# A change to a kernel

A Trainium2 kernel in Tile for eight cores. Each change is traced through the code before it is run; then its result is given, and at the end why.

## The inputs

From the reference program:

~~~python
kernel_name = 'mk_adj_preln_d1_adj_r2_38cd06'
_drawn_inputs = setup_float32
def setup_float32(seed: int=0):
    np.random.seed(seed)
    _w = jnp.asarray
    def _rec_inputs():
        import jax
        import jax.numpy as jnp
        _gk = jax.random.key(0)
        x = 7.22e-05 + 1 * jax.random.normal(jax.random.fold_in(_gk, 1), (128, 128, 512), jnp.float32)
        _a = jax.random.bernoulli(jax.random.fold_in(_gk, 2), 0.03125, (128, 128, 128))
        _a = jnp.logical_or(_a, jnp.swapaxes(_a, -1, -2))
        _a = jnp.logical_or(_a, jnp.eye(128, dtype=bool))
        _af = _a.astype(jnp.float32)
        _af = _af * jax.random.uniform(jax.random.fold_in(_gk, 3), (128, 128, 128), jnp.float32, 0.05, 4.42607)
        adj = _af
        return (x, adj)
    x, adj = _rec_inputs()
    def _L0_gnn_setup():
        import jax, jax.numpy as jnp
        import numpy as np
        NUM_HEADS = 16
        key = jax.random.key(0)
        ks = jax.random.split(key, 7)
        B, N, D = (16, 256, 512)
        return {'x': jax.random.normal(ks[0], (B, N, D), dtype=jnp.float32), 'spatial_encoding': jax.random.normal(ks[1], (B, N, N), dtype=jnp.float32), 'edge_encoding': jax.random.normal(ks[2], (B, N, N), dtype=jnp.float32), 'Wq': jax.random.normal(ks[3], (D, D), dtype=jnp.float32) * D ** (-0.5), 'Wk': jax.random.normal(ks[4], (D, D), dtype=jnp.float32) * D ** (-0.5), 'Wv': jax.random.normal(ks[5], (D, D), dtype=jnp.float32) * D ** (-0.5), 'Wo': jax.random.normal(ks[6], (D, D), dtype=jnp.float32) * D ** (-0.5)}
    _L0_gnn_all = _L0_gnn_setup()
    _L0_gnn_in = {k: v for k, v in _L0_gnn_all.items() if k in ('Wq', 'Wk', 'Wv', 'Wo')}
    del _L0_gnn_all
    return {'x': x, 'adj': adj, 'L0_gnn_Wq': _L0_gnn_in['Wq'], 'L0_gnn_Wk': _L0_gnn_in['Wk'], 'L0_gnn_Wv': _L0_gnn_in['Wv'], 'L0_gnn_Wo': _L0_gnn_in['Wo']}
def setup_float32(seed=0):
    import zlib
    import numpy as np
    out = dict(_drawn_inputs(seed))
    spreads = {}
    factors = {'L0_gnn_Wq': 2.917, 'L0_gnn_Wk': 2.876}
    for name, (base, spread) in spreads.items():
        noise = np.random.default_rng([zlib.crc32(name.encode()), seed]).standard_normal(out[name].shape)
        drawn = base * np.exp(spread * noise) if base else spread * noise
        out[name] = jnp.asarray(drawn.astype(out[name].dtype))
    for name, factor in factors.items():
        out[name] = (out[name] * factor).astype(out[name].dtype)
    return out
def setup_inputs():
    return {k: jnp.asarray(v).astype(jnp.bfloat16) for k, v in setup_float32(0).items()}
~~~

## The kernel

This version passes the check below.

~~~python
import concourse.bass as bass
import concourse.tile as tile
from concourse import mybir
from concourse.libnrt import PhysicalAddress, get_dma_mask_from_physical, logical_to_physical_core_id
from concourse.masks import make_identity
BF = mybir.dt.bfloat16
F32 = mybir.dt.float32
ALU = mybir.AluOpType
ACT = mybir.ActivationFunctionType
AX = mybir.AxisListType
ENG = mybir.EngineType
NB = 16
GB = 4
D = 512
CH = 2
ND = 8
NCH = NB // CH
SCALE = D ** -0.5
EPS = 1e-5
def input_shard_spec():
    ax = ("core_a", "core_b", "hbm")
    return {"x": (ax, None, None), "adj": (ax, None, None)}
def rank0_route(arm):
    rank = arm.logical % 8
    dst_phys = logical_to_physical_core_id(arm.logical - rank, arm.node_id_4)
    pa = PhysicalAddress.from_phys(dst_phys, node_id=arm.node_id_4)
    mask = get_dma_mask_from_physical(arm.pa.phys, dst_phys)
    return rank, pa, mask
def inbound(arm):
    total = 0
    base = arm.logical - arm.logical % 8
    for r in range(1, 8):
        src = logical_to_physical_core_id(base + r, arm.node_id_4)
        total += bin(get_dma_mask_from_physical(src, arm.pa.phys)).count("1")
    return total
def kernel(tc: tile.TileContext, ins: dict, outs: list) -> None:
    nc = tc.nc
    x, adj, out = ins["x"], ins["adj"], outs[0]
    W = [ins["L0_gnn_Wq"], ins["L0_gnn_Wk"], ins["L0_gnn_Wv"], ins["L0_gnn_Wo"]]
    with (
        tc.sbuf_pool(name="const", bufs=1) as cp,
        tc.sbuf_pool(name="big", bufs=1) as bp,
        tc.sbuf_pool(name="work", bufs=2) as wp,
        tc.psum_pool(name="psc", bufs=1) as psc,
        tc.psum_pool(name="ppj", bufs=2) as ppj,
        tc.psum_pool(name="pav", bufs=1) as pav,
    ):
        recv = bp.tile([128, 7, NB - ND, D], BF, name="recv")
        rdram = nc.dram_tensor("rdram", [7, ND, 128, D], BF)
        x_sb = [bp.tile([128, GB, D], BF, name=f"x{g}") for g in range(NB // GB)]
        adjR = [bp.tile([128, GB, 4, 128], BF, name=f"adj{g}") for g in range(NB // GB)]
        y_sb = [bp.tile([128, CH, D], BF, name=f"y{c}") for c in range(NCH)]
        nc.scalar.preload_act_table_set("natural_log_exp_and_others")
        ident = cp.tile([128, 128], BF, name="ident")
        make_identity(nc, ident[:])
        red = cp.tile([128, 32], F32, name="red")
        nc.vector.tensor_reduce(red[:], ident[:].rearrange("p (r i) -> p i r", r=4), axis=AX.X, op=ALU.add)
        i2r = cp.tile([128, 32], BF, name="i2r")
        nc.vector.tensor_scalar(i2r[:], red[:], 2.0, None, op0=ALU.mult)
        ones = cp.tile([128, 32], BF, name="ones")
        nc.vector.memset(ones[:], 1.0)
        mhalf = cp.tile([128, 1], F32, name="mhalf")
        nc.vector.memset(mhalf[:], -0.5)
        def landing(r, c):
            lo = c * CH
            if lo < ND:
                return rdram[r - 1, lo:lo + CH].rearrange("b p d -> p b d")
            return recv[:, r - 1, lo - ND:lo - ND + CH]
        def load_x(g):
            nc.sync.dma_start(out=x_sb[g][:], in_=x[g * GB:(g + 1) * GB].rearrange("b p d -> p b d"))
        def load_adj(g):
            for r in range(4):
                for bb in range(GB):
                    nc.sync.dma_start(out=adjR[g][32 * r:32 * r + 32, bb], in_=adj[g * GB + bb].rearrange("(q j) k -> j q k", q=4))
        w_sb = []
        load_x(0)
        for i in range(4):
            t = wp.tile([128, 4, D], BF, name=f"w{i}", tag="w", bufs=2)
            nc.sync.dma_start(out=t[:], in_=W[i].rearrange("(o p) d -> p o d", p=128))
            w_sb.append(t)
        load_adj(0)
        for g in range(1, NB // GB):
            load_x(g)
            load_adj(g)
        wT = [cp.tile([128, 4, D], BF, name=f"wT{i}") for i in range(4)]
        def prep_w(i):
            t = wT[i]
            for ic in range(4):
                ps = ppj.tile([128, D], BF, name="wtp", tag="pj")
                for o in range(4):
                    nc.tensor.transpose(ps[:, o * 128:(o + 1) * 128], w_sb[i][:, o, ic * 128:(ic + 1) * 128], ident[:])
                if ic % 2:
                    nc.scalar.copy(t[:, ic], ps[:])
                else:
                    nc.vector.tensor_copy(t[:, ic], ps[:])
        wqT, wkT, wvT, woT = wT
        NG = NB // GB
        hTs, qTs, kTs, vs = {}, {}, {}, {}
        def ln_hT(g, bb):
            if bb == 0:
                hTs[g] = wp.tile([128, 4, GB * 128], BF, name="hT")
            xb = x_sb[g][:, bb]
            st = wp.tile([128, 6], F32, name="st", bufs=4)
            nc.vector.bn_stats(st[:], xb)
            mv = wp.tile([128, 2], F32, name="mv", bufs=4)
            nc.vector.bn_aggr(mv[:], st[:])
            ve = wp.tile([128, 1], F32, name="ve", bufs=4)
            nc.gpsimd.tensor_scalar(ve[:], mv[:, 1:2], EPS, None, op0=ALU.add)
            rs = wp.tile([128, 1], F32, name="rs", bufs=4)
            nc.gpsimd.tensor_tensor(rs[:], ve[:], mhalf[:], op=ALU.pow)
            hn = wp.tile([128, D], BF, name="hn", bufs=3)
            nc.vector.tensor_scalar(hn[:], xb, mv[:, 0:1], rs[:], op0=ALU.subtract, op1=ALU.mult)
            ps = ppj.tile([128, 4, 128], BF, name="hTp", tag="pj")
            for ic in range(4):
                nc.tensor.transpose(ps[:, ic], hn[:, ic * 128:(ic + 1) * 128], ident[:])
            nc.vector.tensor_scalar(hTs[g][:, :, bb * 128:(bb + 1) * 128], ps[:], 0.0, None, op0=ALU.max)
        def qk(g, o):
            if o == 0:
                qTs[g] = wp.tile([128, 4, GB * 128], BF, name="qT")
                kTs[g] = wp.tile([128, 4, GB * 128], BF, name="kT")
            for w, dst, sc in ((wqT, qTs[g], SCALE), (wkT, kTs[g], 1.0)):
                ps = ppj.tile([128, 512], F32, name="qkp", tag="pj")
                for ic in range(4):
                    nc.tensor.matmul(ps[:], w[:, ic, o * 128:(o + 1) * 128], hTs[g][:, ic], start=ic == 0, stop=ic == 3)
                nc.scalar.mul(dst[:, o], ps[:], sc)
        def vproj(g, bb):
            if bb == 0:
                vs[g] = wp.tile([128, GB, D], BF, name="v")
            ps = ppj.tile([128, 512], F32, name="vp", tag="pj")
            for ic in range(4):
                nc.tensor.matmul(ps[:], hTs[g][:, ic, bb * 128:(bb + 1) * 128], wvT[:, ic], start=ic == 0, stop=ic == 3)
            nc.vector.tensor_copy(vs[g][:, bb], ps[:])
        Ps = {}
        oTs = {}
        def scores(b):
            g, bb = divmod(b, GB)
            cs = slice(bb * 128, (bb + 1) * 128)
            qT, kT = qTs[g], kTs[g]
            T = psc.tile([128, 4, 4, 128], F32, name="T", tag="sc")
            for q in range(4):
                for r in range(4):
                    p = slice(32 * r, 32 * r + 32)
                    nc.tensor.matmul(T[:, r, :, 32 * q:32 * q + 32], adjR[g][p, bb, q], i2r[p, :].unsqueeze(1).to_broadcast([32, 4, 32]),
                                     start=q == 0, stop=False, tile_position=(32 * r, 0), skip_group_check=True)
            for o in range(4):
                for r in range(4):
                    p = slice(32 * r, 32 * r + 32)
                    nc.tensor.matmul(T[:, r, o], kT[p, o, cs], qT[p, o, cs], start=False, stop=o == 3,
                                     tile_position=(32 * r, 0), skip_group_check=True)
            P = wp.tile([128, 4, 4, 128], BF, name="P")
            for r in range(4):
                nc.scalar.activation(P[:, r], T[:, r], ACT.Exp)
            Ps[b] = P
        def av(b):
            g, bb = divmod(b, GB)
            P, v = Ps.pop(b), vs[g]
            O = pav.tile([128, 4, 128], F32, name="O", tag="O")
            Z = pav.tile([128, 4, 128], F32, name="Z", tag="Z")
            for r in range(4):
                nc.tensor.matmul(Z[32 * r:32 * r + 32], ones[:], P[:, r], start=True, stop=True, tile_position=(0, 32 * r))
            for o in range(4):
                for r in range(4):
                    h = 4 * o + r
                    nc.tensor.matmul(O[32 * r:32 * r + 32, o], v[:, bb, 32 * h:32 * h + 32], P[:, r, o], start=True, stop=True,
                                     tile_position=(0, 32 * r), skip_group_check=True)
            lz = wp.tile([128, 4, 128], F32, name="lz")
            nc.scalar.activation(lz[:], Z[:], ACT.Ln)
            rz = wp.tile([128, 4, 128], F32, name="rz")
            nc.scalar.activation(rz[:], lz[:], ACT.Exp, scale=-1.0)
            oT = wp.tile([128, 4, 128], BF, name="oT", bufs=3)
            nc.vector.tensor_tensor(oT[:], rz[:], O[:], op=ALU.mult)
            oTs[b] = oT
        def outproj(b):
            g, bb = divmod(b, GB)
            oT = oTs.pop(b)
            yp = ppj.tile([128, 512], F32, name="yp", tag="pj")
            for ic in range(4):
                nc.tensor.matmul(yp[:], oT[:, ic], woT[:, ic], start=ic == 0, stop=ic == 3)
            nc.vector.tensor_tensor(y_sb[b // CH][:, b % CH], yp[:], x_sb[g][:, bb], op=ALU.add)
        def send(cc, c):
            for arm in tc.SwitchCoreId([ENG.Pool, ENG.SP], n=128):
                rank, pa, mask = rank0_route(arm)
                if rank == 0:
                    cc.wait_entry_barrier(synchronizes=[])
                    nc.sync.dma_start(out=out[c * CH:(c + 1) * CH].rearrange("b p d -> p b d"), in_=y_sb[c][:])
                    cc.wait_inc(cc.sems[c], inbound(arm), acquire=[landing(r, c) for r in range(1, 8)])
                    for r in range(1, 8):
                        lo = r * NB + c * CH
                        nc.sync.dma_start(out=out[lo:lo + CH].rearrange("b p d -> p b d"), in_=landing(r, c))
                else:
                    cc.remote_dma(landing(rank, c), y_sb[c][:], remote_sem=cc.sems[c],
                                  pid=pa.pnc, routing_id=pa.rid, dma_engine_mask=mask)
        with tc.collective(replica_groups=[list(range(8))], shared_outs=[recv[:], rdram[:]], sems=NCH) as cc:
            prep_w(0)
            for bb in range(GB):
                ln_hT(0, bb)
            for i in range(1, 4):
                prep_w(i)
            for o in range(4):
                qk(0, o)
            for bb in range(GB):
                vproj(0, bb)
            for bb in range(GB):
                ln_hT(1, bb)
            for b in range(NB):
                g, bb = divmod(b, GB)
                scores(b)
                if g + 1 < NG:
                    qk(g + 1, bb)
                    vproj(g + 1, bb)
                av(b)
                if g + 2 < NG:
                    ln_hT(g + 2, bb)
                if b >= 1:
                    outproj(b - 1)
                    if (b - 1) % CH == CH - 1:
                        send(cc, (b - 1) // CH)
            outproj(NB - 1)
            send(cc, NCH - 1)
~~~

## The check

Each version is built for the chip and then run in the instruction-level simulator with its race detector on. The run must end, and the outputs must be finite and agree with the reference within bounds. A version can fail by a data race, a semaphore race, a deadlock, NaN or inf, wrong values, a read of memory that it has not written, or a refusal by the build. The simulator fills memory that was never written with NaN and refuses most reads of bytes that still belong to an earlier tile. Tile gives a tile its slot at its first write; tiles of one tag take their slots in the order in which the code first writes them, while other ready work may be reordered; a deadlock over slots is found when the kernel is built.

## Change 1, to the kernel above

~~~diff
--- before.py
+++ after.py
@@ -1,10 +1,12 @@
 import concourse.bass as bass
 import concourse.tile as tile
 from concourse import mybir
+from concourse.dve_ops import TENSOR_TENSOR_REDUCE_ADD_MAX
 from concourse.libnrt import PhysicalAddress, get_dma_mask_from_physical, logical_to_physical_core_id
 from concourse.masks import make_identity
 BF = mybir.dt.bfloat16
 F32 = mybir.dt.float32
+I32 = mybir.dt.int32
 ALU = mybir.AluOpType
 ACT = mybir.ActivationFunctionType
 AX = mybir.AxisListType
@@ -12,9 +14,10 @@
 NB = 16
 GB = 4
 D = 512
-CH = 2
-ND = 8
-NCH = NB // CH
+CHUNKS = [(0, 4), (4, 8), (8, 12), (12, 14), (14, 15), (15, 16)]
+NCH = len(CHUNKS)
+ND = 12
+BIG = 2.0 ** 58
 SCALE = D ** -0.5
 EPS = 1e-5
 def input_shard_spec():
@@ -49,7 +52,8 @@
         rdram = nc.dram_tensor("rdram", [7, ND, 128, D], BF)
         x_sb = [bp.tile([128, GB, D], BF, name=f"x{g}") for g in range(NB // GB)]
         adjR = [bp.tile([128, GB, 4, 128], BF, name=f"adj{g}") for g in range(NB // GB)]
-        y_sb = [bp.tile([128, CH, D], BF, name=f"y{c}") for c in range(NCH)]
+        y_sb = [bp.tile([128, hi - lo, D], BF, name=f"y{c}") for c, (lo, hi) in enumerate(CHUNKS)]
+        chunk_of = {b: c for c, (lo, hi) in enumerate(CHUNKS) for b in range(lo, hi)}
         nc.scalar.preload_act_table_set("natural_log_exp_and_others")
         ident = cp.tile([128, 128], BF, name="ident")
         make_identity(nc, ident[:])
@@ -57,15 +61,26 @@
         nc.vector.tensor_reduce(red[:], ident[:].rearrange("p (r i) -> p i r", r=4), axis=AX.X, op=ALU.add)
         i2r = cp.tile([128, 32], BF, name="i2r")
         nc.vector.tensor_scalar(i2r[:], red[:], 2.0, None, op0=ALU.mult)
+        red2 = cp.tile([128, 4], F32, name="red2")
+        nc.vector.tensor_tensor(red2[:], red[:, 0:4], red[:, 4:8], op=ALU.add)
+        sel = cp.tile([128, 4, 128], BF, name="sel")
+        nc.vector.tensor_scalar(sel[:], red2[:].unsqueeze(2).to_broadcast([128, 4, 128]), -1.0, None, op0=ALU.mult)
+        mpad = cp.tile([128, 4, 32], BF, name="mpad")
+        nc.vector.memset(mpad[:], 0.0)
+        tiny = cp.tile([128, 1], F32, name="tiny")
+        nc.vector.memset(tiny[:], 2.0 ** -62)
+        adjn = cp.tile([128, NB, 128], BF, name="adjn")
+        az = cp.tile([128, NB], F32, name="az")
+        flags = [cp.tile([128, hi - lo], F32, name=f"flag{c}") for c, (lo, hi) in enumerate(CHUNKS)]
         ones = cp.tile([128, 32], BF, name="ones")
         nc.vector.memset(ones[:], 1.0)
         mhalf = cp.tile([128, 1], F32, name="mhalf")
         nc.vector.memset(mhalf[:], -0.5)
         def landing(r, c):
-            lo = c * CH
+            lo, hi = CHUNKS[c]
             if lo < ND:
-                return rdram[r - 1, lo:lo + CH].rearrange("b p d -> p b d")
-            return recv[:, r - 1, lo - ND:lo - ND + CH]
+                return rdram[r - 1, lo:hi].rearrange("b p d -> p b d")
+            return recv[:, r - 1, lo - ND:hi - ND]
         def load_x(g):
             nc.sync.dma_start(out=x_sb[g][:], in_=x[g * GB:(g + 1) * GB].rearrange("b p d -> p b d"))
         def load_adj(g):
@@ -79,9 +94,13 @@
             nc.sync.dma_start(out=t[:], in_=W[i].rearrange("(o p) d -> p o d", p=128))
             w_sb.append(t)
         load_adj(0)
+        nc.sync.dma_start(out=adjn[:], in_=adj.rearrange("b q k -> q b k"))
         for g in range(1, NB // GB):
             load_x(g)
             load_adj(g)
+        amax = cp.tile([128, NB], F32, name="amax")
+        nc.vector.tensor_reduce(amax[:], adjn[:], axis=AX.X, op=ALU.max, apply_absolute_value=True)
+        nc.vector.tensor_scalar(az[:], amax[:], 0.0, None, op0=ALU.is_equal)
         wT = [cp.tile([128, 4, D], BF, name=f"wT{i}") for i in range(4)]
         def prep_w(i):
             t = wT[i]
@@ -116,8 +135,8 @@
             nc.vector.tensor_scalar(hTs[g][:, :, bb * 128:(bb + 1) * 128], ps[:], 0.0, None, op0=ALU.max)
         def qk(g, o):
             if o == 0:
-                qTs[g] = wp.tile([128, 4, GB * 128], BF, name="qT")
-                kTs[g] = wp.tile([128, 4, GB * 128], BF, name="kT")
+                qTs[g] = wp.tile([128, 4, GB * 128], BF, name="qT", bufs=3)
+                kTs[g] = wp.tile([128, 4, GB * 128], BF, name="kT", bufs=3)
             for w, dst, sc in ((wqT, qTs[g], SCALE), (wkT, kTs[g], 1.0)):
                 ps = ppj.tile([128, 512], F32, name="qkp", tag="pj")
                 for ic in range(4):
@@ -125,35 +144,35 @@
                 nc.scalar.mul(dst[:, o], ps[:], sc)
         def vproj(g, bb):
             if bb == 0:
-                vs[g] = wp.tile([128, GB, D], BF, name="v")
+                vs[g] = wp.tile([128, GB, D], BF, name="v", bufs=3)
             ps = ppj.tile([128, 512], F32, name="vp", tag="pj")
             for ic in range(4):
                 nc.tensor.matmul(ps[:], hTs[g][:, ic, bb * 128:(bb + 1) * 128], wvT[:, ic], start=ic == 0, stop=ic == 3)
             nc.vector.tensor_copy(vs[g][:, bb], ps[:])
         Ps = {}
         oTs = {}
-        def scores(b):
+        def bias_qk_T(b, T):
             g, bb = divmod(b, GB)
             cs = slice(bb * 128, (bb + 1) * 128)
-            qT, kT = qTs[g], kTs[g]
-            T = psc.tile([128, 4, 4, 128], F32, name="T", tag="sc")
             for q in range(4):
                 for r in range(4):
                     p = slice(32 * r, 32 * r + 32)
                     nc.tensor.matmul(T[:, r, :, 32 * q:32 * q + 32], adjR[g][p, bb, q], i2r[p, :].unsqueeze(1).to_broadcast([32, 4, 32]),
                                      start=q == 0, stop=False, tile_position=(32 * r, 0), skip_group_check=True)
-            for o in range(4):
-                for r in range(4):
-                    p = slice(32 * r, 32 * r + 32)
-                    nc.tensor.matmul(T[:, r, o], kT[p, o, cs], qT[p, o, cs], start=False, stop=o == 3,
-                                     tile_position=(32 * r, 0), skip_group_check=True)
+            return [(o, r, kTs[g][32 * r:32 * r + 32, o, cs], qTs[g][32 * r:32 * r + 32, o, cs]) for o in range(4) for r in range(4)]
+        def exp_scores(T):
             P = wp.tile([128, 4, 4, 128], BF, name="P")
             for r in range(4):
                 nc.scalar.activation(P[:, r], T[:, r], ACT.Exp)
-            Ps[b] = P
-        def av(b):
+            return P
+        def scores(b):
+            T = psc.tile([128, 4, 4, 128], F32, name="T", tag="sc")
+            for o, r, k, q in bias_qk_T(b, T):
+                nc.tensor.matmul(T[:, r, o], k, q, start=False, stop=o == 3, tile_position=(32 * r, 0), skip_group_check=True)
+            Ps[b] = exp_scores(T)
+        def weighted(b, P, oT, flag):
             g, bb = divmod(b, GB)
-            P, v = Ps.pop(b), vs[g]
+            v = vs[g]
             O = pav.tile([128, 4, 128], F32, name="O", tag="O")
             Z = pav.tile([128, 4, 128], F32, name="Z", tag="Z")
             for r in range(4):
@@ -163,30 +182,95 @@
                     h = 4 * o + r
                     nc.tensor.matmul(O[32 * r:32 * r + 32, o], v[:, bb, 32 * h:32 * h + 32], P[:, r, o], start=True, stop=True,
                                      tile_position=(0, 32 * r), skip_group_check=True)
-            lz = wp.tile([128, 4, 128], F32, name="lz")
-            nc.scalar.activation(lz[:], Z[:], ACT.Ln)
-            rz = wp.tile([128, 4, 128], F32, name="rz")
+            lz = wp.tile([128, 512], F32, name="lz")
+            nc.scalar.activation(lz[:], Z[:].rearrange("p o q -> p (o q)"), ACT.Ln, bias=tiny[:])
+            rz = wp.tile([128, 512], F32, name="rz")
             nc.scalar.activation(rz[:], lz[:], ACT.Exp, scale=-1.0)
+            nc.vector.tensor_tensor(oT[:].rearrange("p o q -> p (o q)"), rz[:], O[:].rearrange("p o q -> p (o q)"), op=ALU.mult)
+            if flag is not None:
+                junk = wp.tile([128, 512], BF, name="junk")
+                nc.vector.custom_op(TENSOR_TENSOR_REDUCE_ADD_MAX, out=junk[:], in0=Z[:].rearrange("p o q -> p (o q)"), in1=rz[:],
+                                    s0=0.0, s1=1.0, accum_out=flag)
+        def av(b):
+            c = chunk_of[b]
             oT = wp.tile([128, 4, 128], BF, name="oT", bufs=3)
-            nc.vector.tensor_tensor(oT[:], rz[:], O[:], op=ALU.mult)
+            i = b - CHUNKS[c][0]
+            weighted(b, Ps.pop(b), oT, flags[c][:, i:i + 1])
             oTs[b] = oT
-        def outproj(b):
+        def project_out(b, oT):
             g, bb = divmod(b, GB)
-            oT = oTs.pop(b)
+            c = chunk_of[b]
             yp = ppj.tile([128, 512], F32, name="yp", tag="pj")
             for ic in range(4):
                 nc.tensor.matmul(yp[:], oT[:, ic], woT[:, ic], start=ic == 0, stop=ic == 3)
-            nc.vector.tensor_tensor(y_sb[b // CH][:, b % CH], yp[:], x_sb[g][:, bb], op=ALU.add)
+            nc.vector.tensor_tensor(y_sb[c][:, b - CHUNKS[c][0]], yp[:], x_sb[g][:, bb], op=ALU.add)
+        def outproj(b):
+            project_out(b, oTs.pop(b))
+        def exact_softmax(b):
+            g, bb = divmod(b, GB)
+            cs = slice(bb * 128, (bb + 1) * 128)
+            S = psc.tile([128, 4, 4, 128], F32, name="S", tag="sc")
+            for c in range(4):
+                for r in range(4):
+                    p = slice(32 * r, 32 * r + 32)
+                    nc.tensor.matmul(S[32 * c:32 * c + 32, r], i2r[p, :], adjR[g][p, bb, c].unsqueeze(1).to_broadcast([32, 4, 128]),
+                                     start=True, stop=False, tile_position=(32 * r, 32 * c), skip_group_check=True)
+            for o in range(4):
+                for r in range(4):
+                    p = slice(32 * r, 32 * r + 32)
+                    nc.tensor.matmul(S[:, r, o], qTs[g][p, o, cs], kTs[g][p, o, cs], start=False, stop=o == 3,
+                                     tile_position=(32 * r, 0), skip_group_check=True)
+            mx = wp.tile([128, 4, 4], F32, name="mx", bufs=1)
+            mn = wp.tile([128, 4, 4], F32, name="mn", bufs=1)
+            nc.vector.tensor_reduce(mx[:], S[:], axis=AX.X, op=ALU.max)
+            nc.vector.tensor_reduce(mn[:], S[:], axis=AX.X, op=ALU.min)
+            ab = wp.tile([128, 4, 4], F32, name="ab", bufs=1)
+            nc.vector.scalar_tensor_tensor(ab[:], mn[:], -1.0, mx[:], op0=ALU.mult, op1=ALU.max)
+            zr = wp.tile([128, 4, 4], F32, name="zr", bufs=1)
+            nc.vector.tensor_scalar(zr[:], ab[:], 0.0, 30000.0, op0=ALU.is_equal, op1=ALU.mult)
+            sh = wp.tile([128, 4, 4], F32, name="sh", bufs=1)
+            nc.vector.tensor_tensor(sh[:], zr[:], mx[:], op=ALU.add)
+            nc.vector.tensor_copy(mpad[:, :, 0:4], sh[:])
+            nc.vector.tensor_tensor(mpad[:, :, 4:8], sh[:], mpad[:, :, 0:4], op=ALU.subtract)
+            mt = ppj.tile([128, 128], BF, name="mtp", tag="pj")
+            nc.tensor.transpose(mt[:], mpad[:].rearrange("p r i -> p (r i)"), ident[:])
+            mT = wp.tile([128, 128], BF, name="mT", bufs=1)
+            nc.vector.tensor_copy(mT[:], mt[:])
+            T = psc.tile([128, 4, 4, 128], F32, name="T", tag="sc")
+            for o, r, k, q in bias_qk_T(b, T):
+                nc.tensor.matmul(T[:, r, o], k, q, start=False, stop=False, tile_position=(32 * r, 0), skip_group_check=True)
+            for o in range(4):
+                for r in range(4):
+                    p = slice(32 * r, 32 * r + 32)
+                    nc.tensor.matmul(T[:, r, o], sel[p, o], mT[p, :], start=False, stop=o == 3,
+                                     tile_position=(32 * r, 0), skip_group_check=True)
+            oT = wp.tile([128, 4, 128], BF, name="oT", bufs=3)
+            weighted(b, exp_scores(T), oT, None)
+            project_out(b, oT)
+        def guard(c):
+            lo, hi = CHUNKS[c]
+            n = hi - lo
+            bad = wp.tile([128, n], BF, name="bad", bufs=1)
+            nc.vector.scalar_tensor_tensor(bad[:], flags[c][:], BIG, az[:, lo:hi], op0=ALU.is_gt, op1=ALU.max)
+            cnt = ppj.tile([1, 1], F32, name="cnt", tag="pj")
+            for i in range(n):
+                nc.tensor.matmul(cnt[:], ones[:, 0:1], bad[:, i:i + 1], start=i == 0, stop=i == n - 1)
+            cnti = wp.tile([1, 1], I32, name="cnti", bufs=1)
+            nc.vector.tensor_copy(cnti[:], cnt[:])
+            val = nc.values_load(cnti[:], engines=(ENG.PE, ENG.Activation, ENG.DVE), min_val=0, max_val=128 * NB)
+            with tc.If(val > 0):
+                for b in range(lo, hi):
+                    exact_softmax(b)
         def send(cc, c):
+            lo, hi = CHUNKS[c]
             for arm in tc.SwitchCoreId([ENG.Pool, ENG.SP], n=128):
                 rank, pa, mask = rank0_route(arm)
                 if rank == 0:
                     cc.wait_entry_barrier(synchronizes=[])
-                    nc.sync.dma_start(out=out[c * CH:(c + 1) * CH].rearrange("b p d -> p b d"), in_=y_sb[c][:])
+                    nc.sync.dma_start(out=out[lo:hi].rearrange("b p d -> p b d"), in_=y_sb[c][:])
                     cc.wait_inc(cc.sems[c], inbound(arm), acquire=[landing(r, c) for r in range(1, 8)])
                     for r in range(1, 8):
-                        lo = r * NB + c * CH
-                        nc.sync.dma_start(out=out[lo:lo + CH].rearrange("b p d -> p b d"), in_=landing(r, c))
+                        nc.sync.dma_start(out=out[r * NB + lo:r * NB + hi].rearrange("b p d -> p b d"), in_=landing(r, c))
                 else:
                     cc.remote_dma(landing(rank, c), y_sb[c][:], remote_sem=cc.sems[c],
                                   pid=pa.pnc, routing_id=pa.rid, dma_engine_mask=mask)
@@ -213,7 +297,9 @@
                     ln_hT(g + 2, bb)
                 if b >= 1:
                     outproj(b - 1)
-                    if (b - 1) % CH == CH - 1:
-                        send(cc, (b - 1) // CH)
+                    if b == CHUNKS[chunk_of[b - 1]][1]:
+                        guard(chunk_of[b - 1])
+                        send(cc, chunk_of[b - 1])
             outproj(NB - 1)
+            guard(NCH - 1)
             send(cc, NCH - 1)
~~~

### Trace

1. The diff in order.
   - Imports: a custom DVE op and `I32`.
   - Chunks: `CHUNKS` has six unequal entries, `ND = 12`, `BIG = 2**58`; `y_sb` is sized per chunk.
   - Constants: `red2`, `sel`, `mpad`, `tiny`, `adjn`, `az` and `flags` are new.
   - `landing` uses `lo:hi`.
   - Loads: one DMA into `adjn`; `amax` and `az` are computed from it.
   - `qT`, `kT` and `v` get `bufs=3`.
   - `scores` and `av` are split into helpers; Ln gets `bias=tiny`; a custom op writes the flag.
   - `exact_softmax` and `guard` are new, with a runtime `tc.If`.
   - `send` moves chunks by `lo:hi`; the loop calls `guard` before `send`.

2. Chunk indices. `rdram` is [7, 12, 128, 512]. Chunks 0, 1, 2 land at 0:4, 4:8, 8:12. Chunk 3 has lo 12, so it lands in `recv[:, r-1, 0:2]`; chunk 4 takes 2:3 and chunk 5 takes 3:4. `recv` has 16-12 = 4 blocks. Rows `r * NB + lo : r * NB + hi` end at 7*16+16 = 128. All are in bounds and disjoint.

3. Semaphores. `sems=NCH` gives 6, with indices 0 to 5 each used once. Is the target of `inbound(arm)` dependent on size? It sums mask bits over seven senders, one remote DMA per sender and chunk, so the chunk length does not enter. Each chunk has its own semaphore, so no increment of one chunk can meet another's wait.

4. Send timing. At b=4, `outproj(3)` runs and `CHUNKS[0][1] == 4`, so guard 0 and send 0 follow. At b=8 and 12 chunks 1 and 2 go. At b=14 `chunk_of[13]` is 3 with end 14; at b=15 `chunk_of[14]` is 4 with end 15. After the loop chunk 5 goes. Every `y_sb` block has been written before its send, and index `b - CHUNKS[c][0]` stays within each tile.

5. Early DVE work. `amax` is written in the code before `prep_w(0)`, and the `adjn` DMA stands behind the loads of w2 and w3, which need the slots of w0 and w1. Can DVE block on `adjn` while w2 waits for `prep_w(0)`, whose even copies need DVE? That cycle needs DVE to keep source order. `amax` has no tag shared with the copies, so nothing fixes it ahead of them; it is not ready until its DMA is, and the ready copies go first. The dependency graph has no cycle: w2 needs the prep of w0, and `amax` needs only `adjn`.

6. The three buffers. At b=4 `qk(2, 0)` and `vproj(2, 0)` first write group 2 while guard 0 still reads group 0 and group 1 is in use: three live tiles, three slots. At b=8 group 3 needs the slot of group 0, whose last reader is guard 0, issued at b=4. Guard 1 at b=8 reads group 1 with groups 2 and 3 live. This closes for `qT`, `kT` and `v`.

7. Slots inside the `If`. `oT` has three slots. At guard 0, `oTs[4]` is live, leaving two free slots through which the four tiles of `exact_softmax` pass; slots come from a free pool, so the live one need not be reached. `P` for b=4 was consumed by `av(4)` before the guard. Tag `sc` has one slot: `S` is last read by the reduces for `mx` and `mn`, before `T` is first written. Tag `pj` holds `cnt`, then `mt`, then `yp`, each released by its reader.

8. PSUM. `psc` 4 banks, `ppj` 2, `pav` 2: eight, as [128,4,4,128] F32 is 8 KiB. In `S`, the bias matmul for r, c writes bank r, quadrant c with `start=True`; four column quadrants of bank r are cleared separately. The QK matmuls then write bank r with row tile r only. By the Trainium skill's PSUM page the zero region is bank × written quadrants, so no group's bits are lost. No bank sees two row tiles.

9. SBUF. `recv` shrinks from 57344 to 28672 bytes per partition. Growth is 4096 for `adjn`, 12288 for the third slots, 2048 for `junk`, about 1.3 KiB for `sel` and `mpad`, and small items. The total falls, so space closes.

10. The flag. `in0` is Z in PSUM and `in1` is `rz` in SBUF, so only one tensor is from PSUM. The name and `s0=0.0, s1=1.0` read as sum, then maximum from 0. The body of the custom op is not printed. Z is a sum of 128 exponentials: q and k entries have spread near 2, so a score has spread near 1, plus at most about 8.9 from 2*adj. Z stays far below 2**58, and `rz` below 1 or so. Even a summed or multiplied form stays below `BIG`. Each flag column has one writer per b, and chunk lengths match.

11. `az`. `adjn` is laid out q, b, k and reduced over k. The adjacency includes the identity with factors at least 0.05, so no row is zero and `az` is 0. `bad` is 0, `cnt` is 0, and `val` = 0 lies within 0 to 2048. The branch is skipped on these inputs.

12. Guard operands. `ones[:, 0:1]` against `bad[:, i:i+1]`, both bf16 with K=128, gives [1,1]; the first has `start`, and n=1 starts and stops together. `cnti` is an SBUF I32 copy. `values_load` names PE, Activation and DVE, exactly the engines of the branch body: no DMA, Pool or SP instruction is inside. The waits of `send` on `y_sb` across the branch are generated by Tile.

13. Legality of the skipped body. `i2r[p, :]` is K=32, M=32 and the moving operand is [32,4,128], 512 columns, at position (32r, 32c), matching start partitions. `sel[p, o]` is K=32, M=128 with `mT[p, :]` of 128 columns. The transpose output is bf16 in PSUM from a bf16 input. `mpad` is zeroed over all 32 columns before its first read; columns 0:8 are then filled. The reduces write F32. `sel` has -1 where p%32 is o or o+4, matching the high and low parts.

14. Changed common path. Ln gets a [128,1] bias of 2**-62, invisible beside Z, a sum of 128 exponentials. `lz` and `rz` are flattened to 512 with the same order as `O`. Values are unchanged from the earlier kernel.

15. Weighing. No fault follows from the printed lines. The riskiest new access is the branch's reread of group 0 in `qTs`, `kTs` and `vs` after group 2 is written; `bufs=3` closes it. The unseen parts are the custom op and how the builder handles `tc.If` within the collective. The forecast is a pass.

Verdict before the run: it passes the check (chance of passing: 77 in 100).

### Result

The version deadlocked.

~~~text
concourse.bass_interp.DeadlockException: Deadlock detected!
Tile oT_1207 (needed by I-1108, BassTileConditionalBlock from kernel.py::261) is waiting for a slot of tag 'oT' (without tag= or offset=, a tile's tag is its name) of pool 'work' (bufs=3); only 1 of that tag's slots is held (by oT_1034), but this control-flow block can't start until as many are free as its body uses.
If the tiles on a line above must be live at the same time, raise bufs= for their tag or give some of them another tag.
Core 0, ins I-1657, BassTileSwitchBlock from kernel.py::266 deadlocked waiting for instruction I-1656, InstTensorTensor from kernel.py::206 to complete in instruction I-1657
Core 0, ins I-1657, BassTileSwitchBlock from kernel.py::266 deadlocked waiting for instruction I-1245, InstTensorTensor from kernel.py::206 to complete in instruction I-1657
Core 0, ins I-1931, InstMatmult from kernel.py::160 deadlocked waiting for instruction I-1570, InstMatmult from kernel.py::160 to start in instruction I-1931
Core 0, ins I-1932, InstMatmult from kernel.py::160 deadlocked waiting for instruction I-1931, InstMatmult from kernel.py::160 to start in instruction I-1932
Core 0, ins I-1933, InstMatmult from kernel.py::160 deadlocked w
~~~

## Trying a fix

Line 261, I-1108, is `with tc.If(val > 0):`. It lacks slots of `oT` (bufs=3) because oT_1034 is held; the block reserves its body's demand at entry. For chunk 0 the body makes four `oT` tiles, so it likely claims all three slots. At b=4 `av(4)` runs before `guard(0)`, but `outproj(4)` comes at b=5: oT_1034 is likely that tile. Its `yp` has tag `pj`, behind the body's `pj` tiles, so neither side moves. Line 266 waits for the adds at 206, and line 160's matmuls queue; the message is cut. Change 1's `oT` in `exact_softmax` set this off; `guard(1)` and `guard(2)` repeat it. The repair needs slots no outer tile holds. A private tag ends the sharing at every guard and keeps the outer pipeline.

~~~diff
--- before.py
+++ after.py
@@ -245,5 +245,5 @@
                     nc.tensor.matmul(T[:, r, o], sel[p, o], mT[p, :], start=False, stop=o == 3,
                                      tile_position=(32 * r, 0), skip_group_check=True)
-            oT = wp.tile([128, 4, 128], BF, name="oT", bufs=3)
+            oT = wp.tile([128, 4, 128], BF, name="oTe", tag="oTe", bufs=1)
             weighted(b, exp_scores(T), oT, None)
             project_out(b, oT)
~~~

The block now needs one `oTe` slot, which nothing outside holds; inside, each tile is released by its `project_out` before the next is written. The other shared tags, `P`, `lz`, `rz`, `sc`, `O`, `Z` and `pj`, have readers before the guard, so they drain. One slot adds 1024 bytes per partition to roughly 178000, well under 208 KiB. The unprinted custom op and another fault behind the cut message remain the main risks. Chance of passing: 82 in 100.

The patched version passed the check.

The run confirms that the shared `oT` slots stopped the build. The branch is skipped on these inputs, so its arithmetic stays untested, and the patched version was not run on a chip. The patch cures the fault at every guard and keeps the whole change. With `bufs=1`, each `oT` product inside the branch waits for the `project_out` matmuls of the `b` before it.

## Why change 1 failed

The other half is the order of first writes within tag `pj`, which likely keeps the `yp` of the pending `outproj` behind the block.

Before the change `oT` also had `bufs=3` and a tile waiting one trip for its `outproj`, but no control-flow block allocated from the tag. Slots were taken one at a time as readers finished.

On a chip. The build stops while the instructions are being ordered, so no program exists and nothing reaches a chip.

The trace in hindsight. Step 7 went wrong. It counted correctly that `oTs[4]` is live, "leaving two free slots through which the four tiles of `exact_softmax` pass", but treated the `If` body as ordinary code taking slots one by one. The block is scheduled as a discrete unit, and its slots are demanded together at its start.

Step 11 rightly found the branch skipped on these inputs. That does not help, because the slots are assigned when the kernel is built, whether or not the branch is entered at run time.

Step 15's "No fault follows from the printed lines" falls with step 7. It took the reread of group 0 for the riskiest access and looked past the tile that waits across the guard.

The recounts of steps 2, 6, 8 and 9 hold.

To carry over. When a change puts tile allocations inside a `tc.If`, count for each tag the slots that the tiles allocated in the whole body use, at most `bufs`, and compare them with the slots free at its start, counting as held every tile written before it whose last reader cannot run until the block has run.
